# A change to a kernel

A Trainium2 kernel in raw Bass. Each change is traced through the code before it is run; then its result is given, and at the end why.

## The inputs

The reference program's inputs, by name, type and shape:

~~~text
x: float32 [8, 256, 256]
ctx_1024: float32 [8, 256, 256]
mask_BxSxS2_ik1: int32 [8, 256, 256]
L0_xattn_Wq: float32 [256, 256]
L0_xattn_bq: float32 [256]
L0_xattn_Wk: float32 [256, 256]
L0_xattn_bk: float32 [256]
L0_xattn_Wv: float32 [256, 256]
L0_xattn_bv: float32 [256]
L0_xattn_Wo: float32 [256, 256]
L0_xattn_bo: float32 [256]
L0_ffn_router_W: float32 [256, 8]
L0_ffn_router_b: float32 [8]
L0_ffn_W1: float32 [8, 256, 1024]
L0_ffn_b1: float32 [8, 1024]
L0_ffn_W2: float32 [8, 1024, 256]
L0_ffn_b2: float32 [8, 256]
L1_xattn_w_q: float32 [1024, 256]
L1_xattn_w_k: float32 [1024, 256]
L1_xattn_w_v: float32 [1024, 256]
L1_xattn_w_o: float32 [256, 1024]
L1_ffn_gate_w: float32 [8, 256]
L1_ffn_w1: float32 [8, 1024, 256]
L1_ffn_w2: float32 [8, 256, 1024]
L1_ffn_w3: float32 [8, 1024, 256]
L2_ffn_CB: float32 [256, 256]
L2_ffn_SCB: float32 [256]
L2_ffn_bias: float32 [256]
L3_xattn_Wq: float32 [256, 256]
L3_xattn_bq: float32 [256]
L3_xattn_Wk: float32 [256, 256]
L3_xattn_bk: float32 [256]
L3_xattn_Wv: float32 [256, 256]
L3_xattn_bv: float32 [256]
L3_ffn_w1: float32 [1024, 256]
L3_ffn_conv_w: float32 [1024, 1, 3]
L3_ffn_conv_b: float32 [1024]
L3_ffn_w2: float32 [256, 1024]
~~~

## The kernel

This version passes the check below. Parts that the changes do not touch are left out, as marked.

~~~python
from contextlib import ExitStack, contextmanager
import concourse.bass as bass
from concourse import mybir
F32 = mybir.dt.float32
F32R = mybir.dt.float32r
BF16 = mybir.dt.bfloat16
I32 = mybir.dt.int32
U32 = mybir.dt.uint32
ALU = mybir.AluOpType
ACT = mybir.ActivationFunctionType
AX = mybir.AxisListType
P = 128
B, S, D = 8, 256, 256
DK = D // P
TT = B * S // P
TB = S // P
H = 16
D0, D1 = D // H, 64
# ... lines 19 to 21 left out
NEG = -float(2 ** 100)
# ... lines 23 to 40 left out
def attention0(nc, top, x, xt, io, consts, router, load_consts, make_consts):
    G, NG, W = 4, H // 4, 32
    U = H // 2
    HB = P // D0
    HALF, ROWS = P // 2, 3 * D0
    AHEAD = U + 1
    PARTS = ((0, 0, 1), (0, 1, 0))
    LAND = 16 * len(PARTS[0]) * DK
    ST, SC, OB, MB = 0, 2, 4, 6
    with top.stage() as ctx:
# ... lines 51 to 53 left out
        wo = sb("wo", [P, NG, D])
# ... lines 55 to 58 left out
        neg, negT = sb("neg", [P, 3, TB, S], BF16), sb("negT", [P, 3, TB, S], BF16)
        part = sb("part", [P, 2, 2, DK, S], F32R)
        qs, ks = sb("qs", [P, 3, U, S], F32R), sb("ks", [P, 3, U, S], F32R)
# ... lines 62 to 66 left out
        recip, wide = sb("recip", [P, NG * TB * G]), sb("wide", [P, NG * TB * G, W])
        oraw, onorm = sb("oraw", [P, NG, S]), sb("onorm", [P, NG, S])
        rw, logits, xs = router
        xn0, xn1 = sb("xn0", [P, TB, D]), sb("xn1", [P, TB, D])
        st0, st1 = sb("st0", [P, TB, 6]), sb("st1", [P, TB, 6])
        mv0, mv1 = sb("mv0", [P, TB, 2]), sb("mv1", [P, TB, 2])
        half, ve, guess, square, rstd0, rstd1 = (sb(n, [P, TB]) for n in ("half", "ve", "guess", "square", "rstd0", "rstd1"))
        ps = ctx.enter_context(nc.psum_tensor("a0_ps", [P, 8, 512], F32))
        O = ps[:, OB:OB + 2, :].rearrange("p a (c n) -> p (a c) n", c=2)
        (q_in, k_in, v_in, out_in, ctx_in0, ctx_in1, mask_in, set_done, ones_set, q_proj, k_proj, v_proj, q_high, k_high, q_low, k_low,
         q_stacked, v_out, neg_ready, s_ready, max_done, mt_ready, mhi_done, mlo_done, mrow_landed, st_ready,
         exp_done, pv_done, o_out, sums_ready, l_ready, recip_done, wide_done, norm_done, wo_ready, resid_done,
         x_in0, x_in1, half_set, parts_done, stats0, stats1, root_chain, root0, root1, norm0, norm1, turned0, turned1,
         out0, out1, routed, logits_out, stored, ident_in, consts_in, consts_made) = (
             top.semaphore("a0_" + n) for n in (
                 "q_in", "k_in", "v_in", "out_in", "ctx_in0", "ctx_in1", "mask_in", "set_done", "ones_set", "q_proj", "k_proj", "v_proj",
                 "q_high", "k_high", "q_low", "k_low", "q_stacked", "v_out", "neg_ready", "s_ready", "max_done",
                 "mt_ready", "mhi_done", "mlo_done", "mrow_landed", "st_ready", "exp_done", "pv_done", "o_out",
                 "sums_ready", "l_ready", "recip_done", "wide_done", "norm_done", "wo_ready", "resid_done",
                 "x_in0", "x_in1", "half_set", "parts_done", "stats0", "stats1", "root_chain", "root0", "root1", "norm0", "norm1",
                 "turned0", "turned1", "out0", "out1", "routed", "logits_out", "stored", "ident_in", "consts_in", "consts_made"))
        k_stacked = top.for_indirect("a0_k_stacked")
        ctx_in, x_in = (ctx_in0, ctx_in1), (x_in0, x_in1)
        block = ctx.enter_context(nc.Block())
        def is_batch(b):
            return 0 <= b < B
        def is_unit(m):
# ... lines 94 to 99 stand in the diff
                    for j in range(DK):
                        engine.dma_start((qs, ks)[w][j * HALF + t * D0:j * HALF + (t + 1) * D0, b % 3, :, :].bitcast(F32),
                                         part[:, n, w, j, :].bitcast(F32)).then_inc((q_stacked, k_stacked)[w], 16)
        steps = range(-3 * U, B * U + U + 5)
        @block.sync
        def _(sp):
            def load_ctx(b):
                sp.wait_ge(v_proj, b - 1)
                sp.dma_start(ctxT[:, b % 2, :, :], io["ctxT"][b].rearrange("(k p) s -> p k s", p=P)
                             ).then_inc(ctx_in[b % 2], 16)
            def load_mask(b):
                if b >= 1:
                    sp.wait_ge(neg_ready, b)
                sp.dma_start(mask[:, :, :], io["mask"][b].rearrange("(t p) s -> p t s", p=P)).then_inc(mask_in, 16)
                sp.dma_start(maskT[:, :, :], io["maskT"][b].rearrange("(t p) s -> p t s", p=P)).then_inc(mask_in, 16)
            def stack(b):
                if b >= 3:
                    sp.wait_ge(st_ready, (b - 2) * U)
                sp.wait_ge(q_high, b + 1)
                to_stack(sp, 0, 0, b)
                sp.wait_ge(q_low, b + 1)
                to_stack(sp, 0, 1, b)
                if b >= 1:
                    sp.wait_ge(k_high, b + 1)
                    to_stack(sp, 1, 0, b)
                    sp.wait_ge(k_low, b + 1)
                    to_stack(sp, 1, 1, b)
            def shift_rows(b):
                sp.wait_ge(mlo_done, b + 1)
                for n in range(2):
                    for j in range(2):
                        row = j * HALF + ROWS + n
                        sp.dma_start(qs[row:row + 1, b % 3, :, :].bitcast(F32), mpart[j * U:(j + 1) * U, n, :].bitcast(F32)
# ... lines 133 to 147 left out
            sp.dma_start(wo[:, :, :], io["a0_wo"].rearrange("k p n -> p k n")).then_inc(out_in, 16)
# ... lines 149 to 167 left out
        def _(pe):
            def project(w, which, src, done):
                for c in range(DK):
                    for k in range(DK):
                        mm = pe.matmul(ps[:, MB + which, c * S:(c + 1) * S], w[:, k, c * P:(c + 1) * P], src[k],
                                       start=(k == 0), stop=(k == DK - 1))
                mm.then_inc(done, 1)
            def queries(b):
# ... lines 176 to 178 left out
                if b >= 4:
                    pe.wait_ge(resid_done, b - 3)
# ... lines 181 to 188 left out
            def values(b):
                pe.wait_ge(k_low, b + 1)
                if b == 0:
                    pe.wait_ge(v_in, 16 * 2)
                if b >= 3:
                    pe.wait_ge(norm_done, 2 * (b - 2))
                for t in range(TB):
                    for k in range(DK):
                        mm = pe.matmul(ps[:, MB + 1, t * S:(t + 1) * S], ctxT[:, b % 2, k, t * P:(t + 1) * P], wv[:, k, :],
                                       start=(k == 0), stop=(k == DK - 1))
                mm.then_inc(v_proj, 1)
            def shut(first, which, b):
                for j in range(2):
                    for t in range(TB):
                        pe.matmul(ps[:, first + j, t * S:(t + 1) * S], consts["identb"][:, :], which[:, b % 3, t, :],
                                  start=(t == 0), stop=False, skip_group_check=True)
            def pairs(first, left, right, rows, b, u, opens):
                for t in range(TB):
                    for j in range(2):
                        r = slice(j * HALF, j * HALF + rows)
                        mm = pe.matmul(ps[:, first + j, t * S:(t + 1) * S], left[r, b % 3, u, t * P:(t + 1) * P],
                                       right[r, b % 3, u, :], start=opens and t == 0, stop=True, skip_group_check=True)
                return mm
            def scores(k):
                m = k + AHEAD
                if k == 0:
                    pe.wait_ge(max_done, AHEAD)
# ... lines 216 to 226 stand in the diff
                    elif m >= 2:
                        pe.wait_ge(max_done, m - 1)
                    if m % U == 0:
                        pe.wait_ge(q_stacked, (m // U + 1) * LAND)
                        pe.wait_ge(k_stacked, (m // U + 1) * LAND)
                    pairs(bank(m), qs, ks, ROWS, m // U, m % U, True).then_inc(s_ready, 1)
# ... lines 233 to 239 stand in the diff
                    pe.wait_ge(o_out, 2 * (b - 1) + 1)
                for t in range(TB):
                    mm = pe.transpose(ps[0:H, OB, t * P:(t + 1) * P], top_s[:, t, :, :].rearrange("p j u -> p (j u)"),
                                      consts["ident"][:, :])
                mm.then_inc(mt_ready, 1)
            def weigh(b, n):
                pe.wait_ge(exp_done, b * U + (2 * n + 2))
                if n == 0:
                    pe.wait_ge(v_out, b + 1)
                    pe.wait_ge(mlo_done, b + 1)
                    if b == 0:
                        pe.wait_ge(ones_set, 2)
                    else:
                        pe.wait_ge(recip_done, b)
                if n == NG // 2 and b >= 1:
                    pe.wait_ge(o_out, 2 * b)
                if n == NG // 2:
                    pe.wait_ge(out0, min(b + 4, B))
                    if b >= 2:
                        pe.wait_ge(logits_out, b - 1)
                for t in range(TB):
                    for g in range(G):
                        mm = pe.matmul(O[W * g:W * (g + 1), n, :], V[:, b % 3, t, G * n + g, :],
                                       pT[:, n % 2, g, t, :], start=(t == 0), stop=(t == TB - 1))
                mm.then_inc(pv_done, 1)
            def turn_sums(b):
                if b + 1 < B:
                    pe.wait_ge(mlo_done, b + 2)
                pe.wait_ge(o_out, b * 2 + 2)
                for n in range(NG):
                    for t in range(TB):
                        c = (n % 2 * TB + t) * P
                        mm = pe.transpose(ps[:, OB + n // 2, c:c + P], oraw[:, n, t * P:(t + 1) * P],
                                          consts["ident"][:, :])
                mm.then_inc(sums_ready, 1)
            def spread_sums(b):
                made = min(b + 4, B)
                pe.wait_ge(wide_done, b + 1)
                pe.wait_ge(q_low, made)
                pe.wait_ge(k_low, made)
                if b + 3 >= B:
                    pe.wait_ge(v_out, B)
                for c in range(2):
                    for n in range(2):
                        for t in range(TB):
                            g0 = ((2 * c + n) * TB + t) * G
                            mm = pe.transpose(ps[:, MB + c, (n * TB + t) * P:(n * TB + t + 1) * P],
                                              wide[:, g0:g0 + G, :].rearrange("p g w -> p (g w)"),
                                              consts["ident"][:, :])
                    mm.then_inc(l_ready, 1)
            def output(b, t):
                if b == 0 and t == 0:
                    pe.wait_ge(out_in, 16)
                if t == 0:
                    pe.wait_ge(norm_done, b * 2 + 2)
# ... lines 295 to 302 stand in the diff
                    for n in range(DK):
                        mm = pe.transpose(ps[:, OB + 1, n * S + t * P:n * S + (t + 1) * P], xn[:, t, n * P:(n + 1) * P],
                                          consts["ident"][:, :])
                mm.then_inc(done, 1)
            def route(b):
                pe.wait_ge(out1, b + 1)
                for t in range(TB):
                    for n in range(DK):
                        row = b * S + t * P
                        mm = pe.matmul(ps[:, OB + 1, t * E:(t + 1) * E], xt[:, n, row:row + P], rw[:, n, :],
                                       start=(n == 0), stop=(n == DK - 1))
                mm.then_inc(routed, 1)
            def rows_behind(i):
                pe.wait_ge(out0, min(i + 4, B))
                pe.wait_ge(recip_done, min(i, B))
                if i >= 3:
                    pe.wait_ge(logits_out, i - 2)
                turn_rows(i - 2, xn1, norm1, turned1)
            for k in steps:
                i, u = k // U, k % U
                scores(k)
                if u == 0 and is_batch(i + 2):
                    queries(i + 2)
                if u == 0 and is_batch(i - 1):
# ... lines 327 to 333 stand in the diff
                        pe.wait_ge(recip_done, i)
                    if i >= 3:
                        pe.wait_ge(logits_out, i - 2)
                    turn_rows(i + 3, xn0, norm0, turned0)
                if u == 3 and is_batch(i - 1):
                    spread_sums(i - 1)
                if i >= B and u == 3 and is_batch(i - 2):
                    rows_behind(i)
                if i >= B and u == (6 if i == B else 4) and is_batch(i - 2):
                    route(i - 2)
                if u in (2, 4, 6) and is_batch(i):
                    weigh(i, u // 2 - 1)
                if u in (4, 5) and is_batch(i - 1):
                    output(i - 1, u - 4)
                if i < B and u == 4 and is_batch(i - 2):
                    rows_behind(i)
                if i < B and u == 5 and is_batch(i - 2):
                    if i == 2:
                        pe.wait_ge(consts_in, consts["loads"])
# ... lines 353 to 359 stand in the diff
        @block.gpsimd
        def _(pool):
            pool.memset(half[:, :], -0.5).then_inc(half_set, 1)
            pool.memset(ks[:, :, :, :].bitcast(F32), 1.0).then_inc(set_done, 1)
            pool.wait_ge(half_set, 1)
            def widen(b):
                pool.wait_ge(recip_done, b + 1)
                if b >= 1:
                    pool.wait_ge(l_ready, b * 2)
                pool.tensor_copy(wide[:, :, :], recip[:, :].unsqueeze(2).to_broadcast([P, NG * TB * G, W])
                                 ).then_inc(wide_done, 1)
            step = chained(pool, root_chain)
            def root(b, mv, stats_done, rstd, normed, done):
                pool.wait_ge(stats_done, b + 1)
                if b >= 1:
                    pool.wait_ge(normed, TB * b)
                step(pool.tensor_scalar(ve[:, :], mv[:, :, 1], 1.0, EPS, ALU.mult, ALU.add))
                step(pool.tensor_tensor(guess[:, :], ve[:, :], half[:, :], ALU.pow))
                step(pool.tensor_tensor(square[:, :], guess[:, :], guess[:, :], ALU.mult))
                step(pool.tensor_tensor(ve[:, :], square[:, :], ve[:, :], ALU.mult))
                step(pool.tensor_scalar(ve[:, :], ve[:, :], -0.5, 1.5, ALU.mult, ALU.add))
                pool.tensor_tensor(rstd[:, :], guess[:, :], ve[:, :], ALU.mult).then_inc(done, 1)
                pool.wait_ge(done, b + 1)
            for i in range(-3, B + 2):
                if is_batch(i + 3):
                    root(i + 3, mv0, stats0, rstd0, norm0, root0)
                if is_batch(i - 1):
                    widen(i - 1)
                if is_batch(i - 1):
                    root(i - 1, mv1, stats1, rstd1, norm1, root1)
        @block.scalar
        def _(act):
# ... lines 392 to 394 left out
            act.dma_start(wq[:, :, :], io["a0_wq"].rearrange("k p n -> p k n")).then_inc(q_in, 16)
            act.dma_start(ctxT[:, 1, :, :], io["ctxT"][1].rearrange("(k p) s -> p k s", p=P)).then_inc(ctx_in[1], 16)
            def first_keys():
                act.wait_ge(set_done, 1)
                act.wait_ge(k_high, 1)
                to_stack(act, 1, 0, 0)
                act.wait_ge(k_low, 1)
                to_stack(act, 1, 1, 0)
            def rows_turned(b, ready, done):
                act.wait_ge(ready, b + 1)
                act.activation(xt[:, :, b * S:(b + 1) * S], ps[:, OB + 1, :].rearrange("p (k s) -> p k s", k=DK), ACT.Copy
                               ).then_inc(done, 1)
            def keep_logits(b):
                act.wait_ge(routed, b + 1)
                act.activation(logits[:, b * TB:(b + 1) * TB, :],
                               ps[:, OB + 1, 0:TB * E].rearrange("p (t e) -> p t e", t=TB), ACT.Copy).then_inc(logits_out, 1)
            def high(b, n, proj, done):
                act.wait_ge(proj, b + 1)
                if b >= 1:
                    act.wait_ge((q_stacked, k_stacked)[n], b * LAND)
                for c in range(DK):
                    a = act.activation(part[:, 0, n, c, :], ps[:, MB + n, c * S:(c + 1) * S], ACT.Identity,
                                       bias=bqk[:, n, c:c + 1])
                a.then_inc(done, 1)
            def exps(k):
                b, u = k // U, k % U
                act.wait_ge(st_ready, k + 1)
# ... lines 422 to 428 stand in the diff
                    act.wait_ge(mrow_landed, b * 64)
                act.mul(mpart[:, 0, :], ps[0:H, OB, 0:S], -1.0).then_inc(mhi_done, 1)
            for k in steps:
                i, u = k // U, k % U
                if is_unit(k):
                    exps(k)
                if u == 0 and is_batch(i + 2):
                    high(i + 2, 0, q_proj, q_high)
                if u == 1 and (i == -3 or i >= -1 and is_batch(i + 2)):
# ... lines 438 to 444 stand in the diff
                if u == (4 if i < B else 3) and is_batch(i - 2):
                    rows_turned(i - 2, turned1, out1)
                if u == (5 if i < B else 6 if i == B else 4) and is_batch(i - 2):
                    keep_logits(i - 2)
                if u == 6 and is_batch(i + 1):
                    split_maxima(i + 1)
        @block.vector
        def _(dve):
            count = [0]
            def statistics(b, st, mv, root_done, done):
                for t in range(TB):
                    dve.bn_stats(st[:, t, :], x[:, b * TB + t, :]).then_inc(parts_done, 1)
                count[0] += TB
                dve.wait_ge(parts_done, count[0])
                if b >= 1:
                    dve.wait_ge(root_done, b)
                for t in range(TB):
                    ins = dve.bn_aggr(mv[:, t, :], st[:, t, :])
                ins.then_inc(done, 1)
            def normalise_rows(b, mv, rstd, root_done, turned, xn, done):
                dve.wait_ge(root_done, b + 1)
                if b >= 1:
                    dve.wait_ge(turned, b)
                for t in range(TB):
                    dve.tensor_scalar(xn[:, t, :], x[:, b * TB + t, :], mv[:, t, 0:1], rstd[:, t:t + 1],
                                      ALU.subtract, ALU.mult).then_inc(done, 1)
            def prepare(b):
                dve.wait_ge(mask_in, b * 32 + 32)
                if b >= 3:
                    dve.wait_ge(st_ready, (b - 2) * U)
                dve.tensor_scalar(neg[:, b % 3, :, :], mask[:, :, :], 0.0, NEG, ALU.is_equal, ALU.mult)
                dve.tensor_scalar(negT[:, b % 3, :, :], maskT[:, :, :], 0.0, NEG, ALU.is_equal, ALU.mult
                                  ).then_inc(neg_ready, 1)
            def low(b, n, ready, done):
                dve.wait_ge(ready, b + 1)
                for c in range(DK):
                    a = dve.scalar_tensor_tensor(out=part[:, 1, n, c, :], in0=ps[:, MB + n, c * S:(c + 1) * S],
# ... lines 482 to 484 left out
            def add_bias(b):
# ... lines 486 to 490 left out
                dve.tensor_tensor(V[:, b % 3, :, :, 0:D0], ps[:, MB + 1, :].rearrange("p (t h w) -> p t h w", t=TB, h=H),
                                  bv[:, :].rearrange("p (h w) -> p h w", h=H).unsqueeze(1).to_broadcast([P, TB, H, D0]),
                                  ALU.add).then_inc(v_out, 1)
            def maximum(m):
# ... lines 495 to 497 left out
                if m:
                    dve.wait_ge(max_done, m)
                for j in range(2):
                    for t in range(TB):
                        a = dve.tensor_tensor_reduce(out=shut_s[:, j, t, :], in0=ps[:, bank(m) + j, t * S:(t + 1) * S],
                                                     in1=neg[:, m // U % 3, t, :], scale=1.0, scalar=2 * NEG,
                                                     op0=ALU.add, op1=ALU.max,
                                                     accum_out=top_s[:, t, j, m % U:m % U + 1])
                a.then_inc(max_done, 1)
            def split_maxima(b):
                dve.wait_ge(mhi_done, b + 1)
                dve.scalar_tensor_tensor(out=mpart[:, 1, :], in0=ps[0:H, OB, 0:S], scalar=-1.0, in1=mpart[:, 0, :],
                                         op0=ALU.mult, op1=ALU.subtract).then_inc(mlo_done, 1)
            def take_out(b, c):
                dve.wait_ge(pv_done, b * NG + 2 * c + 2)
                if b >= 1:
                    dve.wait_ge(norm_done, b * 2)
                    dve.wait_ge(sums_ready, b)
                dve.tensor_copy(oraw[:, 2 * c:2 * c + 2, :].rearrange("p a n -> p (a n)"), ps[:, OB + c, :]
                                ).then_inc(o_out, 1)
            def reciprocals(b):
                dve.wait_ge(sums_ready, b + 1)
                if b >= 1:
                    dve.wait_ge(wide_done, b)
                sums = ps[:, OB:OB + 2, :].rearrange("p a (n g w) -> p (a n) g w", g=G, w=W)[:, :, :, D0]
                dve.reciprocal(recip[:, :].rearrange("p (a g) -> p a g", g=G), sums).then_inc(recip_done, 1)
            def normalise(b):
# ... lines 525 to 539 stand in the diff
                    if (k + AHEAD) % U == 0:
                        dve.wait_ge(neg_ready, (k + AHEAD) // U + 1)
                    maximum(k + AHEAD)
                if u == 0 and is_batch(i + 2):
                    low(i + 2, 0, q_high, q_low)
                if u == 0 and is_batch(i + 3):
                    dve.wait_ge(x_in[(i + 3) % 2], 16 * ((i + 3) // 2 + 1))
                    statistics(i + 3, st0, mv0, root0, stats0)
                if i == -3 and u == 0:
                    dve.wait_ge(ident_in, 16)
                    make_consts(dve, consts_made, False)
                    dve.wait_ge(consts_made, 2)
                if i == 1 and u == 4:
                    dve.wait_ge(consts_in, consts["loads"])
                    make_consts(dve, consts_made, True)
                if u == 2 and is_batch(i + 3):
                    normalise_rows(i + 3, mv0, rstd0, root0, turned0, xn0, norm0)
                if i == -3 and u == 3:
                    dve.wait_ge(k_in, 16 * 2)
                    low(0, 1, k_high, k_low)
                if i == -2 and u == 1:
                    dve.memset(V[:, :, :, :, :], 0.0).then_inc(ones_set, 1)
                    dve.wait_ge(ones_set, 1)
                    dve.memset(V[:, :, :, :, D0:D0 + 1].rearrange("p s t h w -> p (s t) h w"), 1.0).then_inc(ones_set, 1)
                if u == (4 if i < B else 2) and is_batch(i - 2):
                    if i >= 3:
                        dve.wait_ge(stored, 16 * (i - 2))
                    normalise_rows(i - 2, mv1, rstd1, root1, turned1, xn1, norm1)
                if u == 1 and is_batch(i - 1):
                    reciprocals(i - 1)
                if u == 1 and i >= -1 and is_batch(i + 2):
                    low(i + 2, 1, k_high, k_low)
                if u == (2 if i < 0 else 5) and is_batch(i + 2):
                    prepare(i + 2)
                if u == 3 and is_batch(i - 1):
# ... lines 575 to 583 stand in the diff
                    split_maxima(i + 1)
                if u == 7 and is_batch(i + 2):
                    add_bias(i + 2)
                if u == 7 and is_batch(i):
                    take_out(i, 1)
def split_weights(nc, ctx, io, spare):
    H64 = H * D1
    names = ("wq", "wk", "wv", "wo")
    shapes = ([P, DK, H64], [P, DK, H64], [P, DK, H64], [P, H64 // P, D])
    high = [ctx.enter_context(nc.sbuf_tensor("a1_%s_high" % n, s, F32R)) for n, s in zip(names, shapes)]
    low = [ctx.enter_context(nc.sbuf_tensor("a1_%s_low" % n, s, F32R)) for n, s in zip(names, shapes)]
    raw = [spare[:, n, :] for n in range(2)]
    FIRST = 4
    def beside(pool, i, loaded, made):
        def load(n):
            if n >= 2:
                pool.wait_ge(made, 4 * (n - 1))
            pool.dma_start(raw[n % 2].rearrange("p (a n) -> p a n", a=shapes[n][1]),
                           io["a1_" + names[n]].rearrange("k p n -> p k n")).then_inc(loaded, 16)
        if i in (1, 2):
            load(i - 1)
        if FIRST <= i < FIRST + 16:
            n, step = divmod(i - FIRST, 4)
            cols = slice(step // 2 * H64, (step // 2 + 1) * H64)
            h, l = (t[:, :, :].rearrange("p a n -> p (a n)")[:, cols] for t in (high[n], low[n]))
            if step == 0:
                pool.wait_ge(loaded, 16 * (n + 1))
# ... lines 611 to 646 left out
def attention1(nc, top, x, xt, io, consts, weights, ys, dest, share, router, kept, load_projections):
    U, W = H // 2, D1
    TRI = S + P
    SCORE, SHARE, TURN, VALUE, OUT = 2, 3, 4, 5, 10
    PASSES = ((0, 0), (1, 0), (0, 1))
    QK, OB, SB, TB_ = 0, 1, 2, 6
    AHEAD, BEHIND, ROUTE = U - 3, 2 * U + 7, 3 * U + 3
    rw, logits, xs = router
    with top.stage() as ctx:
# ... lines 656 to 658 left out
        wq, wk, wv, wo = ((h[:, :, :], l[:, :, :]) for h, l in zip(high, low))
# ... lines 660 to 672 left out
        ps = ctx.enter_context(nc.psum_tensor("a1_ps", [P, 8, 512], F32))
        o_ps = ps[:, TB_:TB_ + 2, TRI:TRI + P]
        (ctx_in0, ctx_in1, src_high, src_split, qk_proj, v_proj, qk_high, qk_low,
         v_out, s_ready, max_done, bias_done, exp_done, recip_done, shares_done, t_ready, t_out0, t_out1, pv_done,
         o_high, o_low, wo_ready, resid_done, half_set, added, parts_done, stats2, stats3, root_chain, root2, root3,
         norm2, norm3, turned2, turned3, out2, out3, routed, logits_out, stored, projections_in) = (
             top.semaphore("a1_" + n) for n in (
                 "ctx_in0", "ctx_in1", "src_high", "src_split",
                 "qk_proj", "v_proj", "qk_high", "qk_low", "v_out", "s_ready",
                 "max_done", "bias_done", "exp_done", "recip_done", "shares_done", "t_ready", "t_out0", "t_out1",
                 "pv_done", "o_high", "o_low", "wo_ready", "resid_done", "half_set", "added", "parts_done", "stats2",
# ... lines 684 to 689 left out
        def is_batch(b):
            return 0 <= b < B
# ... lines 692 to 721 left out
        def _(pe):
# ... lines 723 to 742 left out
            def output(m):
                t, c0 = m // 4 % TB, m % 4 * 2
                pe.wait_ge(o_low, upto(m // U * U + c0 + 1))
                if m % U == 0 and m >= U:
                    pe.wait_ge(resid_done, m // U)
                for c in (c0, c0 + 1):
                    mm = three(ps[:, OB, t * S:(t + 1) * S],
                               [[a[:, m // U % 2 * U + c, t * P:(t + 1) * P]] for a in o], [[w[:, c, :]] for w in wo],
                               start=(c == 0), stop=(c == U - 1))
                mm.then_inc(wo_ready, 1)
            def turn(u):
# ... lines 754 to 757 left out
                elif u == 1:
# ... lines 759 to 765 left out
            def scores(u):
                s = u % 2
                if u >= 2:
                    pe.wait_ge(exp_done, upto(u - 2, 4))
# ... lines 770 to 802 left out
            def project_values(u):
                slot, half = u // U % 2, u // 4 % 2
                if u >= 3:
                    pe.wait_ge(exp_done, upto(u - 3, 4))
# ... lines 807 to 811 left out
            def turn_rows(b, n, xn, normed, done):
                for t in range(TB):
                    pe.wait_ge(normed, TB * b + t + 1)
                    if n >= 5 and t == 0:
                        pe.wait_ge(exp_done, upto(min(n - 3, B * U - 2), 4))
# ... lines 817 to 820 left out
            def route(b, n):
                pe.wait_ge(out3, b + 1)
                pe.wait_ge(exp_done, upto(min(n - 3, B * U - 2), 4))
# ... lines 824 to 854 left out
        def _(act):
# ... lines 856 to 878 left out
            def exps(u):
# ... lines 880 to 885 left out
                for i in range(2):
                    for t in range(TB):
                        act.activation(prob[:, s, i, t * P:(P if t == 0 else TRI)],
                                       ps[:, SB + 2 * s + i, t * S:(t * S + P * (t + 1))], ACT.Exp,
                                       bias=bias[:, s, t, i:i + 1], scale=float(D1) ** -0.5,
                                       accum_out=total[:, s, t, i:i + 1]).then_inc(exp_done, 1)
# ... lines 892 to 923 left out
        def _(dve):
            count = [0]
# ... lines 926 to 931 left out
            def statistics(b, st, mv, before, until, root_done, done):
                dve.wait_ge(before, until)
                for t in range(TB):
                    dve.bn_stats(st[:, t, :], x[:, b * TB + t, :]).then_inc(parts_done, 1)
                count[0] += TB
                dve.wait_ge(parts_done, count[0])
                if b >= 1:
                    dve.wait_ge(root_done, b)
                for t in range(TB):
                    ins = dve.bn_aggr(mv[:, t, :], st[:, t, :])
                ins.then_inc(done, 1)
# ... lines 943 to 949 left out
            def out_parts(u):
                s, before = u % (2 * U), u - 2 * U
                dve.wait_ge(pv_done, upto(u))
                if before >= 0:
                    dve.wait_ge(wo_ready, upto(before // U * U + 4 + before % U // 2))
# ... lines 955 to 958 left out
            def residual(u):
                dve.wait_ge(wo_ready, upto(u))
                rows = x[:, u // U * TB:(u // U + 1) * TB, :]
                dve.tensor_tensor(rows, ps[:, OB, :].rearrange("p (t d) -> p t d", t=TB), rows, ALU.add
                                  ).then_inc(resid_done, 1)
# ... lines 964 to 968 left out
            def maxima(u):
                s = u % 2
                dve.wait_ge(s_ready, upto(u))
                if u >= 2:
                    dve.wait_ge(bias_done, upto(u - 2))
                    dve.wait_ge(exp_done, upto(u - 2, 4))
                for t in range(TB):
                    dve.tensor_reduce(top_s[:, s, t, :], ps[:, SB + 2 * s:SB + 2 * s + 2, t * S:t * S + P * (t + 1)], AX.X, ALU.max
                                      ).then_inc(max_done, 1)
                dve.wait_ge(max_done, upto(u, 2))
                dve.tensor_scalar(bias[:, s, :, :], top_s[:, s, :, :], -float(D1) ** -0.5, None, ALU.mult
# ... lines 980 to 986 left out
            def reciprocals(u):
                s = u % 2
                dve.wait_ge(exp_done, upto(u, 4))
# ... lines 990 to 1000 left out
            for n in steps:
# ... lines 1002 to 1021 left out
                if behind(n, 2 * U + 2) is not None:
                    b = behind(n, 2 * U + 2)
                    statistics(b, st3, mv3, resid_done, b + 1, root3, stats3)
# ... lines 1025 to 1081 left out
def chained(engine, sem):
    count = [0]
    def step(ins):
        count[0] += 1
        ins.then_inc(sem, 1)
        engine.wait_ge(sem, count[0])
    return step
def gates0(nc, top, logits, hot, weight, consts):
    with top.stage() as ctx:
# ... lines 1091 to 1102 left out
        def _(act):
            act.wait_ge(shifted, 1)
            act.activation(ex[:, :, :], lb[:, :, :], ACT.Exp).then_inc(exped, 1)
# ... lines 1106 to 1143 left out
def shares1(nc, top, logits, hot1, m1, m2, r1, r2, ctx):
# ... lines 1145 to 1149 left out
    def scalar_work(act):
        act.wait_ge(shifted, 1)
        act.activation(ex1[:, :, :], t1[:, :, :], ACT.Exp).then_inc(exped, 1)
        act.activation(ex2[:, :, :], t2[:, :, :], ACT.Exp).then_inc(exped, 1)
# ... lines 1154 to 1175 left out
def expert_weights(nc, ctx, tag, io, gated):
# ... lines 1177 to 1185 left out
    w["first"] = [nc.alloc_semaphore(name=tag + "first%d" % s) for s in range(2)]
    w["arrivals"] = [16 * (3 if gated else 4), 16 * (3 if gated else 2)]
    def load_first(sp, table, s):
# ... lines 1189 to 1194 left out
        elif s == 0:
# ... lines 1196 to 1200 left out
def dispatch(nc, top, tag, hots, dest, table, NT, order, consts, load_first, xs, weights, kept=None):
    with top.stage() as ctx:
# ... lines 1203 to 1242 left out
        def _(dve):
# ... lines 1244 to 1264 left out
            step(dve.tensor_scalar(base[:, :], base[:, :], float(P), None, ALU.mult))
# ... lines 1266 to 1276 left out
            dve.scalar_tensor_tensor(out=slot[:, :, :], in0=tile[:, :, :], scalar=-float(P), in1=destf[:, :, :],
# ... lines 1278 to 1347 left out
        py = ctx.enter_context(nc.psum_tensor(tag + "py", [P, 2, 512], F32))
# ... lines 1349 to 1527 left out
        py = ctx.enter_context(nc.psum_tensor(tag + "py", [P, 2, 512], F32))
# ... lines 1529 to 1746 left out
def middle(nc, top, x, kept, io, consts, w, ys, dest, weights):
    K = len(weights)
    TURN, AOUT, KV, QP, SC, KP, VP, TP = range(8)
    with top.stage() as ctx:
# ... lines 1751 to 1755 left out
        cbs, scale = sb("cbs", [P, DK, D]), sb("scale", [P, D])
# ... lines 1757 to 1768 left out
        ps = ctx.enter_context(nc.psum_tensor("m_ps", [P, 8, 512], F32))
        gathered = [top.for_indirect("m_gathered%d" % s) for s in range(2)]
        (cx_in0, cx_in1, half_set, scaled, added, parts_done, stats4, stats5, stats6, root_chain,
         root4, root5, root6, norm4, norm5, norm6, turned4, turned5, turned6, out4, out5, out6, kv_ready, kv_out,
         a_ready, resid4, biased, s_ready, resid5, q_ready, q_out, k_ready, k_out, v_ready, v_out, sc_ready, max_done,
         shift_done, exp_done, p_turned, p_out, recip_done, pv_ready, resid6, stats7, asum_done, sum_ready, wchain,
         w1_near, w2_near, w1_done, w2_done) = (top.semaphore("m_" + n) for n in (
             "cx_in0", "cx_in1", "half_set", "scaled", "added", "parts_done", "stats4", "stats5",
             "stats6", "root_chain", "root4", "root5", "root6", "norm4", "norm5", "norm6", "turned4", "turned5",
             "turned6", "out4", "out5", "out6", "kv_ready", "kv_out", "a_ready", "resid4", "biased", "s_ready",
             "resid5", "q_ready", "q_out", "k_ready", "k_out", "v_ready", "v_out", "sc_ready", "max_done",
             "shift_done", "exp_done", "p_turned", "p_out", "recip_done", "pv_ready", "resid6", "stats7", "asum_done",
# ... lines 1781 to 1784 left out
        def is_batch(b):
            return 0 <= b < B
# ... lines 1787 to 1847 left out
        def _(dve):
            count = [0]
# ... lines 1850 to 1859 left out
            def statistics(b, st, mv, before, until, root_done, done):
                dve.wait_ge(before, until)
                for t in range(TB):
                    dve.bn_stats(st[:, t, :], x[:, b * TB + t, :]).then_inc(parts_done, 1)
                count[0] += TB
                dve.wait_ge(parts_done, count[0])
                if b >= 1:
                    dve.wait_ge(root_done, b)
                for t in range(TB):
                    ins = dve.bn_aggr(mv[:, t, :], st[:, t, :])
                ins.then_inc(done, 1)
# ... lines 1871 to 1877 left out
            def maxima(b):
                dve.wait_ge(sc_ready, b + 1)
                dve.tensor_reduce(top_s[:, :], bank(SC), AX.X, ALU.max).then_inc(max_done, 1)
                dve.wait_ge(max_done, b + 1)
                if b >= 1:
                    dve.wait_ge(exp_done, TB * b)
                dve.tensor_scalar(shift[:, :], top_s[:, :], -float(D) ** -0.5, None, ALU.mult).then_inc(shift_done, 1)
# ... lines 1885 to 1891 left out
            def residual6(b):
                dve.wait_ge(exp_done, TB * (b + 1))
# ... lines 1894 to 1902 left out
            def last_statistics(b):
                dve.wait_ge(resid6, TB * (b + 1))
                for t in range(b * TB, (b + 1) * TB):
                    dve.bn_stats(w["stats"][:, t, :], x[:, t, :]).then_inc(stats7, 1)
# ... lines 1907 to 1931 left out
            dve.tensor_scalar(scale[:, :], w["scb"][:, :], 1.0 / 127.0, None, ALU.mult).then_inc(scaled, 1)
            dve.wait_ge(scaled, 1)
            dve.tensor_tensor(cbs[:, :, :], w["cb"][:, :, :], scale[:, :].unsqueeze(1).to_broadcast([P, DK, D]), ALU.mult
# ... lines 1935 to 1966 left out
        def _(pe):
# ... lines 1968 to 2019 left out
            def scores(b):
# ... lines 2021 to 2023 left out
                if b >= 1:
                    pe.wait_ge(exp_done, TB * b)
                for t in range(TB):
                    for k in range(DK):
                        mm = pe.matmul(bank(SC)[:, t, :], qT[:, k, t * P:(t + 1) * P], kT[:, b, k, :],
                                       start=(k == 0), stop=(k == DK - 1))
                mm.then_inc(sc_ready, 1)
            def turn_shares(b):
                pe.wait_ge(exp_done, TB * (b + 1))
# ... lines 2033 to 2093 left out
        def _(act):
# ... lines 2095 to 2097 left out
            def key_values(b):
# ... lines 2099 to 2101 left out
                act.activation(kv[:, b % 3, :, :], bank(KV), ACT.Copy, scale=1.0 / S).then_inc(kv_out, 1)
# ... lines 2103 to 2111 left out
            def exps(b):
# ... lines 2113 to 2116 left out
                for t in range(TB):
                    act.activation(pr[:, t, :], bank(SC)[:, t, :], ACT.Exp, bias=shift[:, t:t + 1],
                                   scale=float(D) ** -0.5, accum_out=l[:, t:t + 1]).then_inc(exp_done, 1)
# ... lines 2120 to 2153 left out
def bit_ffn(nc, top, x, ident, consts, w, out):
    BANKS = 3
    with top.stage() as ctx:
# ... lines 2157 to 2163 left out
        amax, amaxc, rec, qs, qr = (sb(n, [P, TB]) for n in ("amax", "amaxc", "rec", "qs", "qr"))
# ... lines 2165 to 2175 left out
        (pads_set, magic_set, comb, rooted, xn_done, prep, q1_done, q2_done, x_turned, x_high, x_low, h_ready, y0_done, y1_done,
         y2_done, silu_done, s_turned, red_done, s1_done, sq_done, q_turned, sqT_out, o_ready, resid_done, stored) = (
             top.semaphore("f3_" + n) for n in (
                 "pads_set", "magic_set", "comb", "rooted", "xn_done", "prep", "q1_done", "q2_done",
                 "x_turned", "x_high", "x_low", "h_ready", "y0_done", "y1_done", "y2_done", "silu_done", "s_turned",
                 "red_done", "s1_done", "sq_done", "q_turned", "sqT_out", "o_ready", "resid_done", "stored"))
# ... lines 2182 to 2190 left out
        def is_batch(n):
            return 0 <= n < B
# ... lines 2193 to 2195 left out
        def _(sp):
            with sp.Fori(0, B) as b:
                sp.wait_ge(resid_done, 2 * b + 2)
# ... lines 2199 to 2202 left out
        def _(dve):
# ... lines 2204 to 2230 left out
            def token_scale(pair, b, k):
                if k == 0:
                    dve.wait_ge(xn_done, upto(pair, 2 * b + 1, 2))
                    ins = dve.tensor_reduce(amax[:, :], xn[:, :, :], AX.X, ALU.max, apply_absolute_value=True)
                else:
                    dve.wait_ge(prep, upto(pair, 5 * b + k - 1, 5))
                if k == 1:
                    ins = dve.tensor_scalar(amaxc[:, :], amax[:, :], 1e-5, None, ALU.max)
                if k == 2:
                    ins = dve.reciprocal(rec[:, :], amaxc[:, :])
                if k == 3:
                    ins = dve.tensor_scalar(qs[:, :], rec[:, :], 127.0, None, ALU.mult)
                if k == 4:
                    ins = dve.tensor_scalar(qr[:, :], amaxc[:, :], 1.0 / 127.0, None, ALU.mult)
                ins.then_inc(prep, 1)
# ... lines 2246 to 2264 left out
            def tile_scale(pair, b, t, k):
# ... lines 2266 to 2279 left out
                if k == 4:
                    if i >= TB:
                        dve.wait_ge(resid_done, upto(pair, i - TB, TB))
# ... lines 2283 to 2288 left out
            def residual(pair, b, t):
# ... lines 2290 to 2293 left out
                dve.scalar_tensor_tensor(out=xs, in0=po[:, 0:D], scalar=sqr[:, t:t + 1], in1=xs,
                                         op0=ALU.mult, op1=ALU.add).then_inc(resid_done, 1)
# ... lines 2296 to 2316 left out
        def _(act):
# ... lines 2318 to 2320 left out
            def rounded(pair, b):
                for t in range(TB):
# ... lines 2323 to 2325 left out
                    act.activation(q1[:, t, :], xn[:, t, :], ACT.Identity, bias=magic[:, 0:1], scale=qs[:, t:t + 1]
# ... lines 2327 to 2332 left out
            def middle_tap(pair, b, f):
# ... lines 2334 to 2337 left out
                act.activation(y[:, f, :], ph[:, f % BANKS, 1:S + 1], ACT.Identity, bias=cb[:, f:f + 1],
                               scale=cwu[:, f, 1:2]).then_inc(y0_done, 1)
# ... lines 2340 to 2383 left out
        def _(pe):
# ... lines 2385 to 2421 left out
            def product(pair, b, t):
                i = TB * b + t
                pe.wait_ge(sqT_out, upto(pair, i, TB))
                if i >= 1:
                    pe.wait_ge(resid_done, upto(pair, i - 1, TB))
# ... lines 2427 to 2511 left out
def lay_out(i):
# ... lines 2513 to 2517 left out
    def padded(a):
        out = np.zeros(a.shape[:-1] + (H, 32), np.float32)
        out[..., :D0] = a.reshape(a.shape[:-1] + (H, D0))
# ... lines 2521 to 2526 left out
    for n in "qk":
        io["a0_w" + n] = io["a0_w" + n].reshape(D, H // 2, 2, D0).transpose(0, 2, 3, 1).reshape(DK, P, D)
    io["a0_bqk"] = np.stack([f["L0_xattn_b" + n].reshape(H // 2, 2, D0).transpose(2, 0, 1).reshape(P, DK)
                             for n in "qk"], 1)
    io["a0_bv"] = rows(f["L0_xattn_bv"])
    wo = padded(f["L0_xattn_Wo"])
    wo[:, 0, D0] = f["L0_xattn_bo"]
    io["a0_wo"] = t(wo.reshape(D, H * 32)).reshape(H * 32 // P, P, D)
# ... lines 2535 to 2569 left out
~~~

## The check

Each version is built for the chip and then run in the instruction-level simulator with its race detector on. The run must end, and the outputs must be finite and agree with the reference within bounds. A version can fail by a data race, a semaphore race, a deadlock, NaN or inf, wrong values, a read of memory that it has not written, or a refusal by the build. The simulator fills memory that was never written with NaN and refuses most reads of bytes that still belong to an earlier tile.

## Change 1, to the kernel above

~~~diff
--- before.py
+++ after.py
@@ -94,6 +94,8 @@
             return 0 <= m < B * U
         def bank(m):
             return ST if m < AHEAD and m % 2 else SC
+        def turned_bank(k):
+            return SC if k + AHEAD >= B * U and k % 2 else ST
         def to_stack(engine, w, n, b):
             for t, which in enumerate(PARTS[w]):
                 if which == n:
@@ -216,11 +218,14 @@
                 if is_unit(k):
                     if k % U == 0:
                         pe.wait_ge(neg_ready, k // U + 1)
-                    if k >= 1:
+                    if k + AHEAD >= B * U:
+                        pe.wait_ge(max_done, B * U)
+                        pe.wait_ge(exp_done, k - 1)
+                    elif k >= 1:
                         pe.wait_ge(exp_done, k)
                     if k == 0:
                         pe.wait_ge(consts_made, 2)
-                    shut(ST, negT, k // U)
+                    shut(turned_bank(k), negT, k // U)
                 if is_unit(m):
                     if m >= AHEAD:
                         pe.wait_ge(max_done, m)
@@ -233,7 +238,7 @@
                 if is_unit(k):
                     if k % U == 0:
                         pe.wait_ge(mrow_landed, (k // U + 1) * 64)
-                    pairs(ST, ks, qs, ROWS + 2, k // U, k % U, False).then_inc(st_ready, 1)
+                    pairs(turned_bank(k), ks, qs, ROWS + 2, k // U, k % U, False).then_inc(st_ready, 1)
             def turn_maxima(b):
                 pe.wait_ge(max_done, b * U + U)
                 if b >= 1:
@@ -295,8 +300,7 @@
                 for n in range(NG):
                     mm = pe.matmul(ps[:, MB, t * S:(t + 1) * S], onorm[:, n, t * P:(t + 1) * P], wo[:, n, :],
                                    start=(n == 0), stop=(n == NG - 1))
-                if t == TB - 1:
-                    mm.then_inc(wo_ready, 1)
+                mm.then_inc(wo_ready, 1)
             def turn_rows(b, xn, normed, done):
                 for t in range(TB):
                     pe.wait_ge(normed, TB * b + t + 1)
@@ -327,7 +331,7 @@
                     turn_sums(i - 1)
                 if u == 1 and (i == -3 or i >= -1 and is_batch(i + 2)):
                     keys(max(i + 2, 0))
-                if u == (2 if i < 0 else 3) and is_batch(i + 3):
+                if u == (2 if i < -1 else 5 if i < 0 else 3) and is_batch(i + 3):
                     if i == -3:
                         pe.wait_ge(ident_in, 16)
                     if i >= 1:
@@ -353,7 +357,7 @@
                     route(i - 2)
                 if u == 6 and is_batch(i + 1):
                     turn_maxima(i + 1)
-                if u == 7 and is_batch(i + 2):
+                if u == (1 if i == -2 else 7) and is_batch(i + 2):
                     values(i + 2)
                 if u == 7 and is_batch(i):
                     weigh(i, NG - 1)
@@ -422,7 +426,7 @@
                 if k >= 4:
                     act.wait_ge(pv_done, k // 2 - 1)
                 act.activation(pT[:, u // 2 % 2, 2 * (u % 2):2 * (u % 2) + 2, :, :].rearrange("p j t n -> p j (t n)"),
-                               ps[:, ST:ST + 2, :], ACT.Exp, scale=float(D0) ** -0.5).then_inc(exp_done, 1)
+                               ps[:, turned_bank(k):turned_bank(k) + 2, :], ACT.Exp, scale=float(D0) ** -0.5).then_inc(exp_done, 1)
             def split_maxima(b):
                 act.wait_ge(mt_ready, b + 1)
                 if b >= 1:
@@ -438,7 +442,7 @@
                     if i == -3:
                         act.wait_ge(k_in, 16 * 2)
                     high(max(i + 2, 0), 1, k_proj, k_high)
-                if u == (2 if i < 0 else 3) and is_batch(i + 3):
+                if u == (2 if i < -1 else 5 if i < 0 else 3) and is_batch(i + 3):
                     rows_turned(i + 3, turned0, out0)
                 if i == -3 and u == 3:
                     first_keys()
@@ -525,15 +529,29 @@
                 for c in range(2):
                     dve.wait_ge(l_ready, b * 2 + c + 1)
                     if b >= 1:
-                        dve.wait_ge(wo_ready, b)
+                        dve.wait_ge(wo_ready, TB * b)
                     dve.tensor_tensor(onorm[:, 2 * c:2 * c + 2, :].rearrange("p a n -> p (a n)"),
                                       oraw[:, 2 * c:2 * c + 2, :].rearrange("p a n -> p (a n)"), ps[:, MB + c, :],
                                       ALU.mult).then_inc(norm_done, 1)
             def residual(b):
-                dve.wait_ge(wo_ready, b + 1)
+                dve.wait_ge(wo_ready, TB * (b + 1))
                 xs = x[:, b * TB:(b + 1) * TB, :]
                 dve.tensor_tensor(xs, ps[:, MB, :].rearrange("p (t d) -> p t d", t=TB), xs, ALU.add
                                   ).then_inc(resid_done, 1)
+            def last_rows():
+                b = B - 1
+                for t in range(TB):
+                    dve.wait_ge(wo_ready, TB * b + t + 1)
+                    dve.tensor_tensor(x[:, b * TB + t, :], ps[:, MB, t * S:(t + 1) * S], x[:, b * TB + t, :], ALU.add
+                                      ).then_inc(resid_done, 1)
+                    dve.wait_ge(resid_done, b + t + 1)
+                    dve.bn_stats(st1[:, t, :], x[:, b * TB + t, :]).then_inc(parts_done, 1)
+                count[0] += TB
+                dve.wait_ge(parts_done, count[0])
+                dve.wait_ge(root1, b)
+                for t in range(TB):
+                    ins = dve.bn_aggr(mv1[:, t, :], st1[:, t, :])
+                ins.then_inc(stats1, 1)
             for k in steps:
                 i, u = k // U, k % U
                 if is_unit(k + AHEAD):
@@ -575,9 +593,11 @@
                     normalise(i - 1)
                 if u == 4 and is_batch(i):
                     take_out(i, 0)
-                if u == 5 and is_batch(i - 1):
+                if u == 5 and is_batch(i - 1) and i < B:
                     residual(i - 1)
-                if u == 6 and is_batch(i - 1):
+                if u == 5 and i == B:
+                    last_rows()
+                if u == 6 and is_batch(i - 1) and i < B:
                     dve.wait_ge(resid_done, i)
                     statistics(i - 1, st1, mv1, root1, stats1)
                 if u == 6 and is_batch(i + 1):
~~~

### Trace

1. Inventory, in diff order.
 - `turned_bank(k)` is new: SC (banks 2, 3) for odd k with k + 9 >= 64, else ST (banks 0, 1).
 - `scores`: for k >= 55 the waits become `max_done, 64` and `exp_done, k - 1`; `shut` and the second `pairs` go to `turned_bank(k)`.
 - `output`: `wo_ready` is incremented for both t.
 - `turn_rows(2)` and `rows_turned(2)` at i = -1 move from u = 2 to u = 5.
 - `values(0)` moves from i = -2, u = 7 to u = 1.
 - `exps` reads `turned_bank(k)`.
 - `normalise` and `residual` waits on `wo_ready` are scaled by TB.
 - `last_rows()` is new, run at i = 8, u = 5. It touches bank MB, x, st1, mv1, `resid_done`, `parts_done`, `stats1`. The old residual and statistics are skipped at i = 8.

2. Alternating banks: is SC free at k = 55? The last score unit is m = 63, written at k = 54 by `pairs(bank(m), ...)` into SC. `maximum(63)` raises `max_done` to 64 at DVE step 54, after `s_ready` 64 from that same PE step. At k = 55 PE waits `max_done, B * U`, so every read of SC is over. `exp_done, 54` covers exps 0 to 53. Exps 54 may still read ST, but k = 55 writes SC.
 - k = 56 writes ST with `exp_done` 55, so exps 54 is over.
 - k = 57 writes SC with `exp_done` 56, so exps 55 is over.
 - k = 63 writes SC with `exp_done` 62, so exps 61 is over.
 Each wait covers exactly the previous user of its bank pair.

3. Does the looser wait stall or starve anything? `exps(k)` needs `st_ready` k + 1, given by `scores(k)`. `weigh(7, 0)` at k = 58 waits `exp_done` 58, reached by exps 57, whose scores were issued at step 57. `weigh(7, 3)` at k = 63 waits for 64; `scores(63)` precedes it. The pT halves remain guarded by `act.wait_ge(pv_done, k // 2 - 1)`. The max_done wait sits behind step 54, which supplied all that DVE needs. No cycle.

4. Accumulation bits in SC: `shut` starts with `start=(t == 0)` in each bank. Per the Trainium skill's PSUM page, that clears the whole bank's bits in the written quadrants, so the t = 1 half overwrites and `pairs(..., False)` adds. No other group is open in SC after m = 63, so values hold.

5. Early `values(0)`: it writes MB + 1 at i = -2, u = 1. `pe.wait_ge(k_low, b + 1)` shows that `low(0, 1)` (DVE, i = -3, u = 3) has finished reading MB + 1. `v_in` is waited for. `keys` does not run at i = -2. V is not touched until `add_bias(0)`, after the memsets in DVE order. Raising `v_proj` early releases `load_ctx(2)` into ctxT slot 0, whose readers `keys(0)` and `values(0)` both precede that increment on PE. The waits inside `keys` are left out; its next use of MB + 1, at i = -1, still comes after.

6. Moved `turn_rows(2)`: OB + 1 must be free of `rows_turned(1)`. `turn_rows` itself has no out0 wait. The chain is: ACT runs `rows_turned(1)` at i = -2, then `high(1, 0)` gives `q_high` 2, DVE `low(1, 0)` waits for it, then `normalise_rows(2)` raises `norm0`, for which PE waits.
 For `turn_rows(3)` at i = 0, u = 3: ACT runs `rows_turned(2)` at i = -1, u = 5, then `high(2, 0)` gives `q_high` 3, DVE `low(2, 0)`, then `normalise_rows(3)`. The order survives the move. `turn_maxima(0)` at u = 6 uses bank OB, another bank. ACT and PE both place the row work before the maxima, so no circular wait appears.

7. Counts of `wo_ready`: batch b gives 2b + 1, then 2b + 2. `normalise(b)` waits 2b: all outputs of batches 0 to b - 1 have read onorm. `residual(b)` waits 2b + 2: b = 0 gives 2, b = 6 gives 14. Those are complete batches and equivalent to the former waits.

8. `last_rows` in values: b = 7. At t = 0 it waits `wo_ready` 15, adds columns 0 to 255 of MB into x tile 14, and makes `resid_done` 8; the wait for 8 precedes `bn_stats`. At t = 1 it waits 16, and `resid_done` becomes 9. `root1, 7` guards mv1, and `stats1` reaches 8 as `root(7, ...)` needs. Shapes are [128, 256] on both sides. One PSUM input per add is legal.

9. The same lines by bank: what is PE doing when DVE reads at t = 0? `output(7, 0)` is at i = 8, u = 4 and `output(7, 1)` at i = 8, u = 5. For t = 1, `output` has no wait: `if t == 0: pe.wait_ge(norm_done, ...)` belongs to the first half only. Between the two on PE at i = 8 nothing runs: `rows_behind` and `spread_sums` are at u = 3, `route(6)` at u = 6, and `scores(69)` is not a unit.
 So PE issues the four matmuls into `ps[:, MB, 256:512]` directly after the matmul that raises `wo_ready` to 15. DVE is released by that same 15 and reads `ps[:, MB, 0:256]`. Both touch bank 6 on all 128 partitions.
 No semaphore orders the DVE read at t = 0 against PE's t = 1 writes. The PSUM page says that TensorE write against VectorE read in one bank and quadrant raises a collision even for disjoint columns, and that the guard must be by bank.

10. Can timing alone keep them apart? DVE's prior work at i = 8 is `normalise(7)` at u = 3, which had to finish before `output(7, 0)` could start (`norm_done` 16). At u = 4 DVE has no visible work, so it is already at the `wo_ready` wait when 15 comes. PE then streams four further fp32 matmuls into the bank. The overlap is practically assured. The former `residual(7)` waited for the end of both halves and had no such exposure.

11. Weighing: bank alternation, semaphore scaling and both prologue moves close. One fault remains, the read of bank MB by `last_rows` at t = 0 beside the `output(7, 1)` writes. Columns are disjoint, so values would be right in a model without banks; a check that counts bank conflicts should report it. No deadlock, unwritten read or build refusal is visible ahead of it. The forecast is a data race in the form of a PSUM bank conflict.

Verdict before the run: it fails with a data race (chance of passing: 12 in 100).

### Result

The version failed with a data race.

~~~text
PsumBankConflict: PSUM bank conflict (core 0): DVE READ(a0_ps) and the earlier PE WRITE(a0_ps) both use PSUM bank 6, partitions 0-31, and nothing orders them: the earlier instruction is PE instruction #1412 and engine DVE is only synchronized with PE instructions through #1408.
Prior Instruction I-2128 :  PE Matmult out=[dt.float32@a0_ps_set+3328:[[4096, 128], [1, 256]]] in=[dt.float32@a0_wo_set+768:[[1024, 128], [1, 256]], dt.float32@a0_onorm_set+896:[[1024, 128], [1, 128]]] start_tensor_calc=False stop_tensor_calc=True tile_size=(128, 128) tile_position=(0, 0)  update:S[a0_wo_ready]++1
Current Instruction I-3574 : DVE TensorTensor wait:S[a0_wo_ready]>=15 out=[dt.float32@x_set+3584:[[4096, 128], [1, 256]]] in=[dt.float32@a0_ps_set+3072:[[4096, 128], [1, 256]], dt.float32@x_set+3584:[[4096, 128], [1, 256]]] op=AluOpType.add  update:S[a0_resid_done]++1
~~~

## Trying a fix

Step 9 already found this. The message's DVE add waits `a0_wo_ready` >= 15 and reads bank 6 (MB) at offset 3072; PE instruction #1412, the last matmul of `output(7, 1)`, writes that bank at 3328. The DVE is ordered only through #1408, the end of `output(7, 0)`.

~~~diff
--- before.py
+++ after.py
@@ -299,5 +299,5 @@
                     pe.wait_ge(norm_done, b * 2 + 2)
                 for n in range(NG):
-                    mm = pe.matmul(ps[:, MB, t * S:(t + 1) * S], onorm[:, n, t * P:(t + 1) * P], wo[:, n, :],
+                    mm = pe.matmul(ps[:, MB + (t if b == B - 1 else 0), t * S:(t + 1) * S], onorm[:, n, t * P:(t + 1) * P], wo[:, n, :],
                                    start=(n == 0), stop=(n == NG - 1))
                 mm.then_inc(wo_ready, 1)
@@ -543,5 +543,5 @@
                 for t in range(TB):
                     dve.wait_ge(wo_ready, TB * b + t + 1)
-                    dve.tensor_tensor(x[:, b * TB + t, :], ps[:, MB, t * S:(t + 1) * S], x[:, b * TB + t, :], ALU.add
+                    dve.tensor_tensor(x[:, b * TB + t, :], ps[:, MB + t, t * S:(t + 1) * S], x[:, b * TB + t, :], ALU.add
                                       ).then_inc(resid_done, 1)
                     dve.wait_ge(resid_done, b + t + 1)
~~~

The last batch's second half goes to bank 7, so DVE may read bank 6 after count 15. Bank 7 is free: `output(7, 0)` waits `norm_done` 16, after `normalise(7)` read it, and no later printed work of this stage uses it. Counts stay the same, and early tile work survives. The remaining risk is a fault the first one hid, in the moved prologue work, the alternating score banks, or a left-out wait on `resid_done`, which now ends at 9. Chance of passing: 87 in 100.

The patched version passed the check.

The check reports no conflict or other fault in the patched version, the moved work and the bank alternation included; the patched version was not run on a chip. The patch cures the fault: batch 7's second half is written to bank 7 and read from there. It adds no wait and gives up nothing of the change, since the add on the first tile may still start while PE computes the second half. The printed lines show no other place to mend.

## Why change 1 failed

The deciding rule is from the Trainium skill's PSUM page: two engines are kept apart by bank and quadrant, not by address. Before change 1, `if t == TB - 1:` gave one increment after both halves, and `residual` waited for it, so no add could start while PE still wrote the bank.

A chip would be harmed when the accesses overlap: the page reports `PSUM_COLLISION` and mostly wrong data for readers, disjoint columns included.

The trace in hindsight. Step 9 decided it, and it holds. Step 5 rested partly on the left-out waits inside `keys`, and said so. The patched version keeps the bank alternation, the moved `values(0)` and `turn_rows(2)`, and the scaled `wo_ready` waits, so the check's pass supports steps 2 to 8 in the simulator, though no run tested those parts one by one. Step 10's near-certain overlap in time on a chip was not tested; the message shows only that nothing orders the pair.

To carry over. When a consumer's wait is split so that it starts after half of a PSUM bank is filled, check whether the producer's other half targets the same bank. Disjoint columns do not separate two engines; a wait or another bank (or quadrant) does.
